# Two per-batch LoRA residual layers with split-precision matmuls

A Trainium2 kernel in raw Bass, and a series of changes to it. Each change is traced through the code, then its result is given.

The kernel takes 8 batches of 512 tokens whose 2048 features are cut into C = 16 chunks of 128 partitions. For each batch it forms h = x + A0·(B0·x), held as the pair `h_hi` and `h_lo`, and then 16 output tiles of h + W·h + B1·(A1·h), each accumulated in `y_ps[u]` from three high/low products per chunk and one low-rank matmul, after which the vector engine adds h. While the tensor engine works on batch b, the scalar and vector engines split weights and prepare batch b + 1 in the other `h_hi`/`h_lo` pair, and the sync engine issues the loads and stores. Counting semaphores order the engines: `lo_done` rises by 16 per batch, 8 from `x_step` and 8 from `h_split`, while `main_done` is set to 1 at the start and rises by 1 per closed tile.

## The reference

~~~python
import numpy as np
import jax
import jax.numpy as jnp
def _softmax(x, axis=-1):
    return jax.nn.softmax(x, axis=axis)
def _gelu(x):
    return jax.nn.gelu(x, approximate=True)
def _silu(x):
    return jax.nn.silu(x)
def _sigmoid(x):
    return jax.nn.sigmoid(x)
def _layernorm(x, axis=-1, eps=1e-05):
    m = jnp.mean(x, axis=axis, keepdims=True)
    v = jnp.var(x, axis=axis, keepdims=True)
    return (x - m) / jnp.sqrt(v + eps)
def _scatter_add(tgt, idx, src, axis=0):
    return tgt.at[idx].add(src)
def _segment_sum(src, seg, n):
    return jax.ops.segment_sum(src, seg, n)
kernel_name = 'mk_cond_resid_d2_seqx_r2_b44e0b'
def setup_inputs(seed: int=0):
    np.random.seed(seed)
    _w = jnp.asarray
    def _rec_inputs():
        import jax
        import jax.numpy as jnp
        _rk = jax.random.key(seed)
        x = -0.000125 + 0.9999 * jax.random.normal(jax.random.fold_in(_rk, 1), (8, 512, 2048), jnp.float32)
        _lenS = 512 - jax.random.randint(jax.random.fold_in(_rk, 7), (8,), 0, max(1, 512 // 4) + 1, jnp.int32)
        _lenS2 = 512 - jax.random.randint(jax.random.fold_in(_rk, 8), (8,), 0, max(1, 512 // 4) + 1, jnp.int32)
        itok_B_3_7 = jax.random.randint(jax.random.fold_in(_rk, 11), (8,), 3, 8, jnp.int32)
        itok_B_0_15 = jax.random.randint(jax.random.fold_in(_rk, 12), (8,), 0, 16, jnp.int32)
        return (x, itok_B_3_7, itok_B_0_15)
    x, itok_B_3_7, itok_B_0_15 = _rec_inputs()
    def _L0_cond_setup():
        import jax, jax.numpy as jnp
        import numpy as np
        RANK = 16
        ALPHA = 16.0
        SCALING = ALPHA / RANK
        N_ADAPTERS = 8
        IN_F = 2048
        OUT_F = 2048
        BATCH = 4
        SEQ = 1024
        key = jax.random.key(seed)
        kx, ka, kb, ki = jax.random.split(key, 4)
        x = jax.random.normal(kx, (BATCH, SEQ, IN_F), dtype=jnp.float32)
        A = jax.random.normal(ka, (N_ADAPTERS, OUT_F, RANK), dtype=jnp.float32) * 0.02
        B = jax.random.normal(kb, (N_ADAPTERS, RANK, IN_F), dtype=jnp.float32) * 0.02
        adapter_ids = jax.random.randint(ki, (BATCH,), 0, N_ADAPTERS, dtype=jnp.int32)
        return {'x': x, 'A': A, 'B': B, 'adapter_ids': adapter_ids}
    _L0_cond_all = _L0_cond_setup()
    _L0_cond_in = {k: v for k, v in _L0_cond_all.items() if k in ('A', 'B')}
    del _L0_cond_all
    def _L1_cond_setup():
        import jax, jax.numpy as jnp
        import numpy as np
        SCALING = 16.0 / 16
        key = jax.random.key(seed)
        k1, k2, k3, k4, k5 = jax.random.split(key, 5)
        B, S, D_IN, D_OUT, R, N_ADPT = (8, 1024, 2048, 2048, 16, 16)
        x = jax.random.normal(k1, (B, S, D_IN), dtype=jnp.float32)
        adapter_indices = jax.random.randint(k2, (B,), 0, N_ADPT, dtype=jnp.int32)
        W = jax.random.normal(k3, (D_IN, D_OUT), dtype=jnp.float32) * 0.02
        lora_A = jax.random.normal(k4, (N_ADPT, D_IN, R), dtype=jnp.float32) * 0.02
        lora_B = jax.random.normal(k5, (N_ADPT, R, D_OUT), dtype=jnp.float32) * 0.02
        return {'x': x, 'adapter_indices': adapter_indices, 'W': W, 'lora_A': lora_A, 'lora_B': lora_B}
    _L1_cond_all = _L1_cond_setup()
    _L1_cond_in = {k: v for k, v in _L1_cond_all.items() if k in ('W', 'lora_A', 'lora_B')}
    del _L1_cond_all
    return {'x': x, 'itok_B_3_7': itok_B_3_7, 'itok_B_0_15': itok_B_0_15, 'L0_cond_A': _L0_cond_in['A'], 'L0_cond_B': _L0_cond_in['B'], 'L1_cond_W': _L1_cond_in['W'], 'L1_cond_lora_A': _L1_cond_in['lora_A'], 'L1_cond_lora_B': _L1_cond_in['lora_B']}
def reference(x, itok_B_3_7, itok_B_0_15, L0_cond_A, L0_cond_B, L1_cond_W, L1_cond_lora_A, L1_cond_lora_B):
    import jax
    import jax.numpy as jnp
    def _L0_cond_ref(x, A, B, adapter_ids):
        import jax, jax.numpy as jnp
        import numpy as np
        RANK = 16
        ALPHA = 16.0
        SCALING = ALPHA / RANK
        N_ADAPTERS = 8
        IN_F = 2048
        OUT_F = 2048
        BATCH = 4
        SEQ = 1024
        B_sel = B[adapter_ids]
        A_sel = A[adapter_ids]
        Bx = jnp.einsum('bni,bri->bnr', x, B_sel)
        out = jnp.einsum('bnr,bor->bno', Bx, A_sel)
        return out * SCALING
    def _L1_cond_ref(x, adapter_indices, W, lora_A, lora_B):
        import jax, jax.numpy as jnp
        import numpy as np
        SCALING = 16.0 / 16
        base_out = jnp.einsum('bsi,io->bso', x, W)
        A = lora_A[adapter_indices]
        Bm = lora_B[adapter_indices]
        xr = jnp.einsum('bsi,bir->bsr', x, A)
        lora_out = jnp.einsum('bsr,bro->bso', xr, Bm)
        return base_out + lora_out * SCALING
    x = x + _L0_cond_ref(x, L0_cond_A, L0_cond_B, itok_B_3_7)
    x = x + _L1_cond_ref(x, itok_B_0_15, L1_cond_W, L1_cond_lora_A, L1_cond_lora_B)
    return x
_drawn_inputs = setup_inputs
def setup_inputs(seed=0):
    import zlib
    import numpy as np
    out = dict(_drawn_inputs(seed))
    spreads = {}
    factors = {}
    for name, (base, spread) in spreads.items():
        noise = np.random.default_rng([zlib.crc32(name.encode()), seed]).standard_normal(out[name].shape)
        drawn = base * np.exp(spread * noise) if base else spread * noise
        out[name] = jnp.asarray(drawn.astype(out[name].dtype))
    for name, factor in factors.items():
        out[name] = (out[name] * factor).astype(out[name].dtype)
    return out
~~~

## The kernel

This version passes the check below.

~~~python
from contextlib import ExitStack
import concourse.bass as bass
from concourse import mybir
F32 = mybir.dt.float32
F32R = mybir.dt.float32r
I32 = mybir.dt.int32
ALU = mybir.AluOpType
P = 128
def lora_residual_program(nc, xT, ids0, ids1, A0, A0n, B0, W, A1, B1, yT):
    NB = ids0.shape[1]
    NA0, R, D = A0.shape
    NA1 = B1.shape[0]
    C = D // P
    N = xT.shape[3]
    HALF = C // 2
    REP = P // R
    BANDS = 4
    BAND = P // BANDS
    LEAD = 9
    with ExitStack() as ctx:
        def sb(name, shape, dt=F32):
            return ctx.enter_context(nc.sbuf_tensor(name, shape, dt))
        def pb(name, shape):
            return ctx.enter_context(nc.psum_tensor(name, shape, F32))
        def sem(name):
            return ctx.enter_context(nc.semaphore(name))
        h_hi = [sb(f"h_hi{i}", [P, C, N], F32R) for i in range(2)]
        h_lo = [sb(f"h_lo{i}", [P, C, N], F32R) for i in range(2)]
        w_raw = [sb(f"w_raw{i}", [P, C + 1, P]) for i in range(2)]
        w_hi = [sb(f"w_hi{i}", [P, C + 1, P], F32R) for i in range(2)]
        w_lo = [sb(f"w_lo{i}", [P, C, P], F32R) for i in range(2)]
        xh = [sb(f"xh{i}", [P, 2, N]) for i in range(2)]
        b_raw = sb("b_raw", [P, C, R])
        a1_raw = sb("a1_raw", [P, C, R])
        a0_raw = sb("a0_raw", [P, C, R])
        lr_stk = [sb(f"lr_stk{i}", [P, 2, 2, 2, 2, R], F32R) for i in range(2)]
        a0_rep = [sb(f"a0_rep{i}", [P, 2, REP, R]) for i in range(2)]
        g_stk = sb("g_stk", [P, 2, 2, 2, R], F32R)
        a_raw = [sb(f"a_raw{i}", [P, 2 * P]) for i in range(2)]
        a_stk = [sb(f"a_stk{i}", [P, 2 * P], F32R) for i in range(2)]
        bx_stk = sb("bx_stk", [P, N], F32R)
        xr_stk = sb("xr_stk", [P, N], F32R)
        y_out = [sb(f"y_out{i}", [P, N]) for i in range(2)]
        ids = sb("ids", [1, 2, NB], I32)
        y_ps = [pb(f"y_ps{i}", [P, N]) for i in range(2)]
        hd_ps = pb("hd_ps", [P, 2, N])
        lr_ps = pb("lr_ps", [P, N])
        g_ps = pb("g_ps", [P, R])
        ids_loaded = sem("ids_loaded")
        w_loaded = [sem(f"w_loaded{i}") for i in range(2)]
        x_loaded = [sem(f"x_loaded{i}") for i in range(2)]
        a_loaded = [sem(f"a_loaded{i}") for i in range(2)]
        b_loaded = sem("b_loaded")
        a1_loaded = sem("a1_loaded")
        a0_loaded = sem("a0_loaded")
        y_stored = [sem(f"y_stored{i}") for i in range(2)]
        w_hi_done = sem("w_hi_done")
        w_lo_done = sem("w_lo_done")
        main_done = sem("main_done")
        y_hi_added = sem("y_hi_added")
        y_done = sem("y_done")
        a0_rep_done = sem("a0_rep_done")
        lr_hi_done = sem("lr_hi_done")
        x_hi_done = sem("x_hi_done")
        prep_mm_done = sem("prep_mm_done")
        a_hi_done = sem("a_hi_done")
        a_lo_done = sem("a_lo_done")
        x_joined = sem("x_joined")
        hd_done = sem("hd_done")
        h_added = sem("h_added")
        h_hi_done = sem("h_hi_done")
        lo_done = sem("lo_done")
        g_hi_done = sem("g_hi_done")
        g_lo_done = sem("g_lo_done")
        bx_hi_done = sem("bx_hi_done")
        bx_lo_done = sem("bx_lo_done")
        bx_done = sem("bx_done")
        xr_done = sem("xr_done")
        xr_hi_done = sem("xr_hi_done")
        xr_lo_done = sem("xr_lo_done")
        xr_stacked = sem("xr_stacked")
        lr_zeroed = sem("lr_zeroed")
        g_zeroed = sem("g_zeroed")
        block = ctx.enter_context(nc.Block())
        def two(chunk):
            return bass.ds(chunk, 2)
        @block.sync
        def _(sp):
            sp.dma_start(ids[:, 0, :], ids0).then_inc(ids_loaded, 16)
            sp.dma_start(ids[:, 1, :], ids1).then_inc(ids_loaded, 16)
            sp.wait_ge(ids_loaded, 32)
            def id0(b):
                return sp.value_load(ids[0:1, 0, bass.ds(b, 1)], min_val=0, max_val=NA0 - 1)
            def id1(b):
                return sp.value_load(ids[0:1, 1, bass.ds(b, 1)], min_val=0, max_val=NA1 - 1)
            def rows_rep(dst, src):
                return dst, src.unsqueeze(0).broadcast_to([REP, R, src.shape[-1]])
            def load_w(b, j, u, a1, first=False):
                if not first:
                    sp.wait_ge(w_lo_done, b * C + j - 1)
                sp.dma_start(w_raw[u][:, 0:C, :], W[bass.ds(j, 1), :, :, :].rearrange("a p c n -> (a p) c n")
                             ).then_inc(w_loaded[u], 16)
                dst, src = rows_rep(w_raw[u][:, C, :], B1[bass.ds(a1, 1), :, bass.ds(j * P, P)]
                                    .rearrange("a r n -> (a r) n"))
                sp.dma_start(dst, src).then_inc(w_loaded[u], 16)
            def load_x(bp, j, u, first=False):
                if not first:
                    sp.wait_ge(lo_done, bp * C + j - 1)
                sp.dma_start(xh[u][:, :, :], xT[bass.ds(bp * HALF + j, 1), :, :, :]
                             .rearrange("a p c n -> (a p) c n")).then_inc(x_loaded[u], 16)
            def load_a(bp, k, u, a0, first=False):
                if not first:
                    sp.wait_ge(a_lo_done, bp * HALF + k - 1)
                dst, src = rows_rep(a_raw[u][:, :], A0[bass.ds(a0, 1), :, bass.ds(k * 2 * P, 2 * P)]
                                    .rearrange("a r n -> (a r) n"))
                sp.dma_start(dst, src).then_inc(a_loaded[u], 16)
            def load_low_rank(bp, a0, a1, first=False):
                if not first:
                    sp.wait_ge(prep_mm_done, bp * HALF)
                for dst, src, a, loaded in ((b_raw, B0, a0, b_loaded), (a1_raw, A1, a1, a1_loaded),
                                            (a0_raw, A0n, a0, a0_loaded)):
                    sp.dma_start(dst[:, :, :], src[bass.ds(a, 1), :, :, :].rearrange("a p c r -> (a p) c r")
                                 ).then_inc(loaded, 16)
            def store_y(s, u):
                sp.wait_ge(y_done, s + 1)
                sp.dma_start(yT[bass.ds(s, 1), :, :].rearrange("a p n -> (a p) n"), y_out[u][:, :]
                             ).then_inc(y_stored[u], 16)
            for u in range(2):
                sp.sem_inc(y_stored[u], 1)
            a0, a1 = id0(0), id1(0)
            load_low_rank(0, a0, a1, first=True)
            for u in range(2):
                load_x(0, u, u, first=True)
            with sp.Fori(1, HALF // 2) as jj:
                for u in range(2):
                    load_x(0, 2 * jj + u, u)
            for u in range(2):
                load_w(0, u, u, a1, first=True)
            for u in range(2):
                load_a(0, u, u, a0, first=True)
            with sp.Fori(1, HALF // 2) as kk:
                for u in range(2):
                    load_a(0, 2 * kk + u, u, a0)
            def batch(b, prep=True, first=False):
                a1_now = id1(b)
                if prep:
                    a0, a1 = id0(b + 1), id1(b + 1)
                    load_low_rank(b + 1, a0, a1)
                def slot(jj, u, kind):
                    j = 2 * jj + u
                    if not (first and isinstance(j, int) and j < 2):
                        load_w(b, j, u, a1_now)
                    if kind == "x":
                        load_x(b + 1, j, u)
                    elif kind == "h":
                        load_a(b + 1, j - HALF, u, a0)
                    if not (first and isinstance(j, int) and j < 3):
                        store_y(b * C + j - 3, 1 - u)
                ahead = 2 if first else 0
                for jj in range(ahead):
                    for u in range(2):
                        slot(jj, u, "x")
                if prep:
                    with sp.Fori(ahead, HALF // 2) as jj:
                        for u in range(2):
                            slot(jj, u, "x")
                    with sp.Fori(HALF // 2, HALF) as jj:
                        for u in range(2):
                            slot(jj, u, "h")
                else:
                    with sp.Fori(0, HALF) as jj:
                        for u in range(2):
                            slot(jj, u, None)
            batch(0, first=True)
            with sp.Fori(1, NB - 1) as b:
                batch(b)
            batch(NB - 1, prep=False)
            for s in range(NB * C - 3, NB * C):
                store_y(s, s % 2)
            for u in range(2):
                sp.wait_ge(y_stored[u], 16 * (NB * C // 2) + 1)
        @block.scalar
        def _(act):
            def split_w(s, u, first=False):
                act.wait_ge(w_loaded[u], (s - u) * 16 + 32)
                if not first:
                    act.wait_ge(main_done, s)
                act.copy(w_hi[u][:, :, :], w_raw[u][:, :, :]).then_inc(w_hi_done, 1)
            def x_step(bp, par, j, u, first=False):
                if not first:
                    act.wait_ge(prep_mm_done, bp * HALF + j - 1)
                for which, (raw, loaded) in enumerate(((b_raw, b_loaded), (a1_raw, a1_loaded))):
                    act.wait_ge(loaded, bp * 16 + 16)
                    last = act.copy(lr_stk[u][:, :, which, :, 0, :],
                                    raw[:, two(2 * j), :].unsqueeze(2).broadcast_to([P, 2, 2, R]))
                last.then_inc(lr_hi_done, 1)
                act.wait_ge(a0_loaded, bp * 16 + 16)
                act.copy(a0_rep[u][:, :, :, :],
                         a0_raw[:, two(2 * j), :].unsqueeze(2).broadcast_to([P, 2, REP, R])
                         ).then_inc(a0_rep_done, 1)
                act.wait_ge(x_loaded[u], (bp * HALF + j - u) * 8 + 16)
                act.copy(h_hi[par][:, two(2 * j), :], xh[u][:, :, :]).then_inc(x_hi_done, 1)
            def bx_split(bp):
                act.wait_ge(prep_mm_done, (bp + 1) * HALF)
                act.copy(bx_stk[0:P // 2, :], lr_ps[0:P // 2, :]).then_inc(bx_hi_done, 1)
                act.copy(g_stk[:, 1, :, 0, :], g_ps[:, :].unsqueeze(1).broadcast_to([P, 2, R])
                         ).then_inc(g_hi_done, 1)
                act.wait_ge(bx_lo_done, bp + 1)
                act.copy(bx_stk[P // 2:P, :], bx_stk[0:P // 2, :].bitcast(F32)).then_inc(bx_done, 1)
            def a_split(bp, j, u, first=False):
                n = bp * HALF + j - HALF
                act.wait_ge(a_loaded[u], (n - u) * 8 + 16)
                if not first:
                    act.wait_ge(hd_done, n - 1)
                act.copy(a_stk[u][:, :], a_raw[u][:, :]).then_inc(a_hi_done, 1)
            def h_split(bp, par, j, u):
                k = j - HALF
                act.wait_ge(h_added, bp * HALF + k + 1)
                act.copy(h_hi[par][:, two(2 * k), :], xh[u][:, :, :]).then_inc(h_hi_done, 1)
            def xr_split(b):
                act.wait_ge(xr_done, b + 1)
                act.copy(xr_stk[P // 2:P, :], lr_ps[P // 2:P, :]).then_inc(xr_hi_done, 1)
                act.wait_ge(xr_lo_done, b + 1)
                act.copy(xr_stk[0:P // 2, :], xr_stk[P // 2:P, :].bitcast(F32)).then_inc(xr_stacked, 1)
            for u in range(2):
                x_step(0, 0, u, u, first=True)
            with act.Fori(1, HALF // 2) as jj:
                for u in range(2):
                    x_step(0, 0, 2 * jj + u, u)
            for u in range(2):
                split_w(u, u, first=True)
            bx_split(0)
            for u in range(2):
                a_split(0, HALF + u, u, first=True)
                h_split(0, 0, HALF + u, u)
            xr_split(0)
            with act.Fori(HALF // 2 + 1, HALF) as jj:
                for u in range(2):
                    a_split(0, 2 * jj + u, u)
                    h_split(0, 0, 2 * jj + u, u)
            def batch(b, par, prep=True, first=False):
                def x_slot(j, u, w_split=True):
                    if w_split:
                        split_w(b * C + j + 1, 1 - u)
                    x_step(b + 1, 1 - par, j, u)
                if not first:
                    xr_split(b)
                    if prep:
                        act.wait_ge(xr_lo_done, b + 1)
                if not prep:
                    split_w(b * C + 1, 1)
                    with act.Fori(1, HALF) as jj:
                        for u in range(2):
                            split_w(b * C + 2 * jj + u, u)
                    return
                if first:
                    x_slot(0, 0, w_split=False)
                    x_slot(1, 1)
                with act.Fori(1 if first else 0, HALF // 2) as jj:
                    for u in range(2):
                        x_slot(2 * jj + u, u)
                bx_split(b + 1)
                with act.Fori(HALF // 2, HALF) as jj:
                    for u in range(2):
                        j = 2 * jj + u
                        a_split(b + 1, j, u)
                        split_w(b * C + j + 1, 1 - u)
                        h_split(b + 1, 1 - par, j, u)
            batch(0, 0, first=True)
            batch(1, 1)
            with act.Fori(1, NB // 2 - 1) as pair:
                for par in range(2):
                    batch(2 * pair + par, par)
            batch(NB - 2, 0)
            batch(NB - 1, 1, prep=False)
        @block.vector
        def _(dve):
            def split_w(s, u):
                dve.wait_ge(w_hi_done, s + 1)
                dve.tensor_tensor(w_hi[u][P // 2:P, C, :], w_raw[u][P // 2:P, C, :],
                                  w_hi[u][P // 2:P, C, :].bitcast(F32), ALU.subtract)
                dve.tensor_tensor(w_lo[u][:, :, :], w_raw[u][:, 0:C, :],
                                  w_hi[u][:, 0:C, :].bitcast(F32), ALU.subtract).then_inc(w_lo_done, 1)
            def x_step(bp, par, j, u):
                dve.wait_ge(lr_hi_done, bp * HALF + j + 1)
                for which, raw in enumerate((b_raw, a1_raw)):
                    dve.tensor_tensor(lr_stk[u][:, :, which, :, 1, :],
                                      raw[:, two(2 * j), :].unsqueeze(2).broadcast_to([P, 2, 2, R]),
                                      lr_stk[u][:, :, which, :, 0, :].bitcast(F32), ALU.subtract)
                dve.wait_ge(x_hi_done, bp * HALF + j + 1)
                dve.tensor_tensor(h_lo[par][:, two(2 * j), :], xh[u][:, :, :],
                                  h_hi[par][:, two(2 * j), :].bitcast(F32), ALU.subtract).then_inc(lo_done, 1)
            def bx_split(bp):
                dve.wait_ge(bx_hi_done, bp + 1)
                dve.tensor_tensor(bx_stk[BAND:2 * BAND, :], lr_ps[BAND:2 * BAND, :],
                                  bx_stk[BAND:2 * BAND, :].bitcast(F32), ALU.subtract).then_inc(bx_lo_done, 1)
                dve.wait_ge(g_hi_done, bp + 1)
                dve.tensor_tensor(g_stk[P // 2:P, 1, :, 0, :],
                                  g_ps[P // 2:P, :].unsqueeze(1).broadcast_to([P // 2, 2, R]),
                                  g_stk[P // 2:P, 1, :, 0, :].bitcast(F32), ALU.subtract).then_inc(g_lo_done, 1)
                dve.wait_ge(g_lo_done, bp + 1)
                dve.memset(g_ps[:, :], 0.0)
            def join_x(bp, par, j, u):
                k = j - HALF
                dve.wait_ge(lo_done, bp * C + HALF)
                dve.tensor_tensor(xh[u][:, :, :], h_hi[par][:, two(2 * k), :].bitcast(F32),
                                  h_lo[par][:, two(2 * k), :].bitcast(F32), ALU.add).then_inc(x_joined, 1)
            def a_split(bp, j, u):
                dve.wait_ge(a_hi_done, bp * HALF + j - HALF + 1)
                dve.tensor_tensor(a_stk[u][P // 2:P, :], a_raw[u][P // 2:P, :],
                                  a_stk[u][P // 2:P, :].bitcast(F32), ALU.subtract).then_inc(a_lo_done, 1)
            def h_split(bp, par, j, u):
                k = j - HALF
                n = bp * HALF + k
                dve.wait_ge(x_joined, n + 1)
                dve.wait_ge(hd_done, n + 1)
                dve.tensor_tensor(xh[u][:, :, :], hd_ps[:, :, :], xh[u][:, :, :], ALU.add).then_inc(h_added, 1)
                dve.wait_ge(h_hi_done, n + 1)
                dve.tensor_tensor(h_lo[par][:, two(2 * k), :], xh[u][:, :, :],
                                  h_hi[par][:, two(2 * k), :].bitcast(F32), ALU.subtract).then_inc(lo_done, 1)
            def xr_split(b):
                dve.wait_ge(xr_hi_done, b + 1)
                dve.tensor_tensor(xr_stk[3 * BAND:P, :], lr_ps[3 * BAND:P, :],
                                  xr_stk[3 * BAND:P, :].bitcast(F32), ALU.subtract).then_inc(xr_lo_done, 1)
                dve.wait_ge(xr_lo_done, b + 1)
                dve.memset(lr_ps[:, :], 0.0).then_inc(lr_zeroed, 1)
            def finish_y(b, par, j, u):
                s = b * C + j
                dve.wait_ge(main_done, s + 2)
                dve.wait_ge(y_stored[u], (s - u) * 8 + 1)
                one = bass.ds(j, 1)
                dve.tensor_tensor(y_out[u][:, :], y_ps[u][:, :],
                                  h_hi[par][:, one, :].rearrange("p a n -> p (a n)").bitcast(F32),
                                  ALU.add).then_inc(y_hi_added, 1)
                dve.wait_ge(y_hi_added, s + 1)
                dve.tensor_tensor(y_out[u][:, :], y_out[u][:, :],
                                  h_lo[par][:, one, :].rearrange("p a n -> p (a n)").bitcast(F32),
                                  ALU.add).then_inc(y_done, 1)
            dve.memset(g_ps[:, :], 0.0)
            dve.memset(lr_ps[:, :], 0.0).then_inc(lr_zeroed, 1)
            dve.memset(g_stk[:, :, :, :, :].bitcast(F32), 0.0).then_inc(g_zeroed, 1)
            for u in range(2):
                x_step(0, 0, u, u)
            with dve.Fori(1, HALF // 2) as jj:
                for u in range(2):
                    x_step(0, 0, 2 * jj + u, u)
            for u in range(2):
                split_w(u, u)
            bx_split(0)
            for u in range(2):
                a_split(0, HALF + u, u)
                join_x(0, 0, HALF + u, u)
                h_split(0, 0, HALF + u, u)
            xr_split(0)
            with dve.Fori(HALF // 2 + 1, HALF) as jj:
                for u in range(2):
                    j = 2 * jj + u
                    a_split(0, j, u)
                    join_x(0, 0, j, u)
                    h_split(0, 0, j, u)
            def batch(b, par, prep=True, first=False):
                def x_slot(j, u, w_split=True):
                    if w_split:
                        split_w(b * C + j + 1, 1 - u)
                    x_step(b + 1, 1 - par, j, u)
                    finish_y(b, par, j, u)
                if not first:
                    xr_split(b)
                if not prep:
                    with dve.Fori(0, HALF - 1) as jj:
                        for u in range(2):
                            j = 2 * jj + u
                            split_w(b * C + j + 1, 1 - u)
                            finish_y(b, par, j, u)
                    split_w(b * C + C - 1, 1)
                    for j in range(C - 2, C):
                        finish_y(b, par, j, j % 2)
                    return
                if first:
                    x_slot(0, 0, w_split=False)
                    x_slot(1, 1)
                with dve.Fori(1 if first else 0, HALF // 2) as jj:
                    for u in range(2):
                        x_slot(2 * jj + u, u)
                bx_split(b + 1)
                with dve.Fori(HALF // 2, HALF) as jj:
                    for u in range(2):
                        j = 2 * jj + u
                        a_split(b + 1, j, u)
                        join_x(b + 1, 1 - par, j, u)
                        split_w(b * C + j + 1, 1 - u)
                        h_split(b + 1, 1 - par, j, u)
                        finish_y(b, par, j, u)
            batch(0, 0, first=True)
            batch(1, 1)
            with dve.Fori(1, NB // 2 - 1) as pair:
                for par in range(2):
                    batch(2 * pair + par, par)
            batch(NB - 2, 0)
            batch(NB - 1, 1, prep=False)
        @block.tensor
        def _(pe):
            def low_rank_in(bp, par, j, u):
                pe.wait_ge(lr_zeroed, bp + 1)
                pe.wait_ge(lo_done, bp * C + j + 1)
                for c in range(2):
                    cols = lr_stk[u][:, c, :, :, :, :].rearrange("p w d s r -> p (w d s r)")
                    for x in (h_hi[par], h_lo[par]):
                        pe.matmul(lr_ps[:, :], cols,
                                  x[:, bass.ds(2 * j + c, 1), :].rearrange("p a n -> p (a n)"),
                                  start=False, stop=False, skip_group_check=True)
                pe.wait_ge(a0_rep_done, bp * HALF + j + 1)
                for c in range(2):
                    last = pe.matmul(g_ps[:, :], a0_rep[u][:, c, :, :].rearrange("p a r -> p (a r)"),
                                     a1_raw[:, bass.ds(2 * j + c, 1), :].rearrange("p a r -> p (a r)"),
                                     start=False, stop=False, skip_group_check=True)
                last.then_inc(prep_mm_done, 1)
            def low_rank_join(bp):
                pe.wait_ge(bx_done, bp + 1)
                pe.wait_ge(g_lo_done, bp + 1)
                pe.matmul(lr_ps[:, :], g_stk[:, :, :, :, :].rearrange("p w d s r -> p (w d s r)"), bx_stk[:, :],
                          start=False, stop=True, skip_group_check=True).then_inc(xr_done, 1)
            def h_delta(bp, j, u, first=False):
                n = bp * HALF + j - HALF
                pe.wait_ge(bx_done, bp + 1)
                pe.wait_ge(a_lo_done, n + 1)
                if not first:
                    pe.wait_ge(h_added, n)
                for c in range(2):
                    last = pe.matmul(hd_ps[:, c, :], a_stk[u][:, c * P:(c + 1) * P], bx_stk[:, :],
                                     start=True, stop=True)
                last.then_inc(hd_done, 1)
            def main(b, par, j, u, chunks):
                for c in chunks:
                    if c == 0:
                        pe.wait_ge(w_lo_done, b * C + j + 1)
                    for w, h in ((w_hi, h_hi), (w_hi, h_lo), (w_lo, h_hi)):
                        pe.matmul(y_ps[u][:, :], w[u][:, c, :], h[par][:, c, :],
                                  start=(c == 0 and w is w_hi and h is h_hi), stop=False)
            def low_rank_out(b, u):
                pe.wait_ge(xr_stacked, b + 1)
                pe.matmul(y_ps[u][:, :], w_hi[u][:, C, :], xr_stk[:, :], start=False, stop=True
                          ).then_inc(main_done, 1)
            def slot(b, par, j, u):
                pe.wait_ge(lo_done, (b + 1) * C - 1)
                main(b, par, j, u, range(C - 2))
                pe.wait_ge(lo_done, (b + 1) * C)
                main(b, par, j, u, range(C - 2, C))
                low_rank_out(b, u)
            def batch(b, par, prep=True, first=False):
                if not prep:
                    with pe.Fori(0, HALF) as jj:
                        for u in range(2):
                            slot(b, par, 2 * jj + u, u)
                    return
                if first:
                    for done, steps in ((2, (0, 1)), (3, (2, 3))):
                        slot(b, par, done, done % 2)
                        for j in steps:
                            low_rank_in(b + 1, 1 - par, j, j % 2)
                with pe.Fori(2 if first else 0, HALF // 2) as jj:
                    for u in range(2):
                        slot(b, par, 2 * jj + u, u)
                        low_rank_in(b + 1, 1 - par, 2 * jj + u, u)
                with pe.Fori(HALF // 2, HALF) as jj:
                    for u in range(2):
                        j = 2 * jj + u
                        main(b, par, j, u, range(LEAD))
                        h_delta(b + 1, j, u)
                        main(b, par, j, u, range(LEAD, C))
                        low_rank_out(b, u)
                low_rank_join(b + 1)
            pe.sem_inc(main_done, 1)
            with pe.Fori(0, HALF // 2) as jj:
                for u in range(2):
                    low_rank_in(0, 0, 2 * jj + u, u)
            low_rank_join(0)
            h_delta(0, HALF, 0, first=True)
            for k in range(HALF):
                if k + 1 < HALF:
                    h_delta(0, HALF + k + 1, (k + 1) % 2)
                pe.wait_ge(lo_done, HALF + k + 1)
                for u in range(2):
                    main(0, 0, u, u, (2 * k, 2 * k + 1))
            for u in range(2):
                low_rank_out(0, u)
            batch(0, 0, first=True)
            batch(1, 1)
            with pe.Fori(1, NB // 2 - 1) as pair:
                for par in range(2):
                    batch(2 * pair + par, par)
            batch(NB - 2, 0)
            batch(NB - 1, 1, prep=False)
_INS = ["xT", "ids0", "ids1", "A0", "A0n", "B0", "W", "A1", "B1"]
def kernel(x, itok_B_3_7, itok_B_0_15, L0_cond_A, L0_cond_B, L1_cond_W, L1_cond_lora_A, L1_cond_lora_B):
    import numpy as np
    import concourse.bacc as bacc
    from concourse.bass_utils import run_bass_kernel_spmd
    nb, n, d = x.shape
    c = d // P
    a0, b0, w, a1, b1 = (np.asarray(v) for v in (L0_cond_A, L0_cond_B, L1_cond_W, L1_cond_lora_A,
                                                 L1_cond_lora_B))
    r = a0.shape[2]
    laid = {
        "xT": np.asarray(x).transpose(0, 2, 1).reshape(nb, c // 2, 2, P, n).transpose(0, 1, 3, 2, 4)
                           .reshape(nb * c // 2, P, 2, n),
        "ids0": np.asarray(itok_B_3_7).reshape(1, nb),
        "ids1": np.asarray(itok_B_0_15).reshape(1, nb),
        "A0": a0.transpose(0, 2, 1),
        "A0n": a0.reshape(-1, c, P, r).transpose(0, 2, 1, 3),
        "B0": b0.reshape(-1, r, c, P).transpose(0, 3, 2, 1),
        "W": w.reshape(c, P, c, P).transpose(2, 1, 0, 3),
        "A1": a1.reshape(-1, c, P, r).transpose(0, 2, 1, 3),
        "B1": b1,
    }
    nc = bacc.Bacc("TRN2", target_bir_lowering=False, num_devices=1)
    arrays, args = {}, []
    for name in _INS:
        a = np.ascontiguousarray(laid[name])
        arrays[f"in_{name}"] = a
        args.append(nc.dram_tensor(f"in_{name}", a.shape, mybir.dt.from_np(a.dtype), kind="ExternalInput").ap())
    out = nc.dram_tensor("out_y", (nb * c, P, n), F32, kind="ExternalOutput").ap()
    lora_residual_program(nc, *args, out)
    got = run_bass_kernel_spmd(nc, [arrays], core_ids=[0]).results[0]["out_y"]
    return np.ascontiguousarray(got.reshape(nb, d, n).transpose(0, 2, 1))
~~~

## The check

Each version is built for the chip and then run in the instruction-level simulator with its race detector on. The run must end, and the outputs must be finite and agree with the reference within bounds. A version can fail by a data race (a PSUM bank conflict among them), a semaphore race, a deadlock, NaN or inf, wrong values, a read of memory that it has not written, or a refusal by the build. The simulator fills memory that was never written with NaN and refuses most reads of bytes that still belong to an earlier tile.

## Change 1, to the kernel above

~~~diff
--- before.py
+++ after.py
@@ -442,7 +442,6 @@
                 pe.matmul(y_ps[u][:, :], w_hi[u][:, C, :], xr_stk[:, :], start=False, stop=True
                           ).then_inc(main_done, 1)
             def slot(b, par, j, u):
-                pe.wait_ge(lo_done, (b + 1) * C - 1)
                 main(b, par, j, u, range(C - 2))
                 pe.wait_ge(lo_done, (b + 1) * C)
                 main(b, par, j, u, range(C - 2, C))
~~~

The edit removes from `slot` the wait for `lo_done` at `(b + 1) * C - 1`, leaving only the later wait before the last two chunks. Two things are to be checked: whether the `w_lo_done` wait in `main` places a batch's first reads of chunk `C - 3` after `h_split` has written it in `h_hi` and `h_lo`, and whether the remaining `lo_done` wait covers chunks `C - 2` and `C - 1`.

`main` waits at chunk 0 of batch b's first tile for `w_lo_done` at `b * C + 1`. That count comes from `split_w(b * C, 0)`, issued by the vector engine in `batch(b - 1)` at j = 15, ahead of that pass's `h_split`. Chunks 12 and 13 are k = 6, written in the pass j = 14, where the `h_lo` subtract first waits for the scalar engine's `h_hi_done`. Five vector instructions lie between that subtract and the counting one: two in `finish_y`, then `a_split`, `join_x` and the first of `split_w`. That first one starts at partition `P // 2` and the counting one at partition 0. The Trainium skill (VectorE: DVE Perf Modes) models a Vector instruction whose SBUF input starts in another quadrant than the last one read as held: it starts only when every earlier Vector instruction has finished. Chunk 13 is therefore in place. Batch 0 has the prologue's `lo_done` wait, which asks for 16 at k = 7.

Each batch adds 16 to `lo_done`, and the sixteenth increment belongs to the `h_split` of k = 7, which writes chunks 14 and 15. The remaining wait at `(b + 1) * C` needs that increment, so `range(C - 2, C)` reads finished data. Later tiles of the batch follow the same wait.

Verdict: it passes the check.

Result: the version passed the check.

## Change 2, on top of change 1

~~~diff
--- before.py
+++ after.py
@@ -326,7 +326,7 @@
                 dve.memset(lr_ps[:, :], 0.0).then_inc(lr_zeroed, 1)
             def finish_y(b, par, j, u):
                 s = b * C + j
-                dve.wait_ge(main_done, s + 2)
+                dve.wait_ge(main_done, s + 1)
                 dve.wait_ge(y_stored[u], (s - u) * 8 + 1)
                 one = bass.ds(j, 1)
                 dve.tensor_tensor(y_out[u][:, :], y_ps[u][:, :],
@@ -447,6 +447,8 @@
                 main(b, par, j, u, range(C - 2, C))
                 low_rank_out(b, u)
             def batch(b, par, prep=True, first=False):
+                if not first:
+                    pe.wait_ge(lo_done, (b + 1) * C - 1)
                 if not prep:
                     with pe.Fori(0, HALF) as jj:
                         for u in range(2):
~~~

The edit lowers the `main_done` count awaited in `finish_y` from `s + 2` to `s + 1` and adds a `lo_done` wait at the head of each non-first tensor-engine `batch`. Two things are to be checked: whether `finish_y` reads `y_ps[u]` only after `low_rank_out` has closed slot `s`, and whether the new `lo_done` count is reached without tensor-engine work queued behind it.

`pe.sem_inc(main_done, 1)` sets `main_done` to 1 before any tile, and `low_rank_out` adds 1 per tile. A count of `s + 1` therefore means that s tiles are closed, numbers 0 to s - 1. For s = 0 the wait asks for 1, and `y_stored[0]` also starts at 1, so both waits in `finish_y(0, 0, 0, 0)` pass at once. The last wait on tensor work ahead of it is `hd_done` at 8, from the `h_delta` issued before the k = 6 `main` calls. The chunk 14 and 15 matmuls into `y_ps[0]` start once the last prologue `h_split` raises `lo_done` to 16. The vector engine then runs `x_step(1, 1, 0, 0)` and reads `y_ps[0]` with nothing ordering the two.

The head wait for `(b + 1) * C - 1` needs `h_split` up to j = 14, hence the `h_delta` of j = 14, which the tensor engine issued in `batch(b - 1)`. That wait can be met.

`y_ps[0]` is 512 fp32 per partition, one bank. The Trainium skill (PSUM — Partial Sum Buffer) names simultaneous tensor write and vector read there a collision, and the sum is unfinished.

Verdict: it fails with a data race.

Result: the version failed with a data race.

~~~text
PsumBankConflict: PSUM bank conflict (core 0): DVE READ(y_ps0) and the earlier PE WRITE(y_ps0) both use PSUM bank 0, partitions 0-31, and nothing orders them: the earlier instruction is PE instruction #155 and engine DVE is only synchronized with PE instructions through #137. Two engines may not access one 2048-byte PSUM bank within the same 32-partition quadrant at the same time, reads included and whether or not their bytes overlap (here partitions 0-127 on PE and 0-127 on DVE): the bank is one single-ported RAM per partition and the hardware does not arbitrate. On trn2 the NEFF runs to completion and NRT reports TRAINIUM_NC_ERROR_TYPE_PSUM_COLLISION (NRT_EXEC_COMPLETED_WITH_ERR, code 1004), a colliding read can return corrupted data and a colliding Activation or DVE write is mostly dropped; measured for every pairing of a PE write, an Activation read or write and a DVE read or write in one block, clean across quadrants and across banks. Order the two with a semaphore wait, or put them on different banks. (neuron-cc's scheduler fences such pairs, in a pass concourse does not run; Tile serializes the accesses to each PSUM bank.)
[cut]
~~~

## Change 3, to the kernel above

~~~diff
--- before.py
+++ after.py
@@ -454,8 +454,9 @@
                             slot(b, par, 2 * jj + u, u)
                     return
                 if first:
-                    for done, steps in ((2, (0, 1)), (3, (2, 3))):
-                        slot(b, par, done, done % 2)
+                    low_rank_in(b + 1, 1 - par, 0, 0)
+                    for j, steps in ((2, (1, 2)), (3, (3,))):
+                        slot(b, par, j, j % 2)
                         for j in steps:
                             low_rank_in(b + 1, 1 - par, j, j % 2)
                 with pe.Fori(2 if first else 0, HALF // 2) as jj:
@@ -474,16 +475,16 @@
             with pe.Fori(0, HALF // 2) as jj:
                 for u in range(2):
                     low_rank_in(0, 0, 2 * jj + u, u)
+            h_delta(0, HALF, 0, first=True)
             low_rank_join(0)
-            h_delta(0, HALF, 0, first=True)
             for k in range(HALF):
                 if k + 1 < HALF:
-                    h_delta(0, HALF + k + 1, (k + 1) % 2)
+                    h_delta(0, HALF + k + 1, (k + 1) % 2, first=(k == 0))
                 pe.wait_ge(lo_done, HALF + k + 1)
                 for u in range(2):
                     main(0, 0, u, u, (2 * k, 2 * k + 1))
-            for u in range(2):
-                low_rank_out(0, u)
+                    if k + 1 == HALF:
+                        low_rank_out(0, u)
             batch(0, 0, first=True)
             batch(1, 1)
             with pe.Fori(1, NB // 2 - 1) as pair:
~~~

The edit moves tensor-engine calls in the prologue and in the first `batch`, and passes `first=True` to the second `h_delta`, which skips its `h_added` wait. Two things are to be checked: whether that `h_delta` overwrites `hd_ps` only after `h_split` has read the previous product, and whether the `low_rank_in` calls moved ahead of `slot` wait on nothing that those slots must first produce.

The second `h_delta` is j = 9, n = 1, and it still waits for `a_lo_done` at 2. The vector prologue issues `a_split(0, 8, 0)`, `join_x`, `h_split(0, 0, 8, 0)` and only then `a_split(0, 9, 1)`, which gives the second count. Inside that `h_split`, the add reading `hd_ps` raises `h_added`; the scalar engine waits for it before raising `h_hi_done`, and the vector engine waits for `h_hi_done` before going on. So `a_lo_done` at 2 follows the finished read. The first `h_delta`, now ahead of `low_rank_join(0)`, needs `bx_done` and `a_lo_done` at 1, which rest on the eight earlier `low_rank_in` calls.

`low_rank_in` j = 0 now precedes tile 2. It needs `lr_zeroed` at 2, from the prologue's `xr_split`, and `lo_done` at 17 and `a0_rep_done` at 9, from an `x_step` whose scalar half needs `prep_mm_done` at 7. Step j = 2 now precedes tile 3. Its `lo_done` of 19 follows `finish_y` of tile 1 and `split_w(3, 1)`, which need `main_done` at 3, and its scalar half needs `prep_mm_done` at 9, from step 0. Neither waits for its tile.

Verdict: it passes the check.

Result: the version passed the check.

## Change 4, on top of change 3

~~~diff
--- before.py
+++ after.py
@@ -479,7 +479,7 @@
             low_rank_join(0)
             for k in range(HALF):
                 if k + 1 < HALF:
-                    h_delta(0, HALF + k + 1, (k + 1) % 2, first=(k == 0))
+                    h_delta(0, HALF + k + 1, (k + 1) % 2)
                 pe.wait_ge(lo_done, HALF + k + 1)
                 for u in range(2):
                     main(0, 0, u, u, (2 * k, 2 * k + 1))
~~~

The edit drops the `first=(k == 0)` argument, so the prologue's second `h_delta` again waits for `h_added`. Two things are to be checked: whether `h_added` can reach 1 using only tensor-engine work issued before that wait, with `low_rank_join(0)` now after the first `h_delta`, and whether that count means that `h_split` has finished reading `hd_ps` before it is overwritten.

The second `h_delta` is j = 9 with n = 1, so it waits for `h_added` at 1. That increment comes from the vector engine's `h_split(0, 0, 8, 0)`, which waits for `x_joined` at 1 and `hd_done` at 1. `x_joined` needs `lo_done` at 8 from the prologue's `x_step` calls, and `hd_done` comes from the first `h_delta`, issued earlier. Between the two stands `low_rank_join(0)`, which waits for `bx_done` and `g_lo_done` at 1. Both come from `bx_split(0)`, which rests on `prep_mm_done` at 8 from the eight `low_rank_in` calls. No tensor instruction behind the wait is needed, so the count is reached.

The `then_inc(h_added, 1)` sits on the `tensor_tensor` whose inputs are `hd_ps[:, :, :]` and `xh[u]`, both chunks at once, and it is the only reader of `hd_ps`. It fires when that instruction completes. The new product starts after `h_added` reaches 1, so product 0 has been consumed. For each later k the call waits for `h_added` at k + 1, one count per product already written.

Verdict: it passes the check.

Result: the version passed the check.

## Change 5, on top of change 1

~~~diff
--- before.py
+++ after.py
@@ -70,6 +70,7 @@
         h_added = sem("h_added")
         h_hi_done = sem("h_hi_done")
         lo_done = sem("lo_done")
+        g_done = sem("g_done")
         g_hi_done = sem("g_hi_done")
         g_lo_done = sem("g_lo_done")
         bx_hi_done = sem("bx_hi_done")
@@ -116,7 +117,8 @@
                 sp.dma_start(dst, src).then_inc(a_loaded[u], 16)
             def load_low_rank(bp, a0, a1, first=False):
                 if not first:
-                    sp.wait_ge(prep_mm_done, bp * HALF)
+                    sp.wait_ge(lo_done, bp * C - HALF)
+                    sp.wait_ge(g_done, bp)
                 for dst, src, a, loaded in ((b_raw, B0, a0, b_loaded), (a1_raw, A1, a1, a1_loaded),
                                             (a0_raw, A0n, a0, a0_loaded)):
                     sp.dma_start(dst[:, :, :], src[bass.ds(a, 1), :, :, :].rearrange("a p c r -> (a p) c r")
@@ -194,15 +196,12 @@
                     last = act.copy(lr_stk[u][:, :, which, :, 0, :],
                                     raw[:, two(2 * j), :].unsqueeze(2).broadcast_to([P, 2, 2, R]))
                 last.then_inc(lr_hi_done, 1)
-                act.wait_ge(a0_loaded, bp * 16 + 16)
-                act.copy(a0_rep[u][:, :, :, :],
-                         a0_raw[:, two(2 * j), :].unsqueeze(2).broadcast_to([P, 2, REP, R])
-                         ).then_inc(a0_rep_done, 1)
                 act.wait_ge(x_loaded[u], (bp * HALF + j - u) * 8 + 16)
                 act.copy(h_hi[par][:, two(2 * j), :], xh[u][:, :, :]).then_inc(x_hi_done, 1)
             def bx_split(bp):
                 act.wait_ge(prep_mm_done, (bp + 1) * HALF)
                 act.copy(bx_stk[0:P // 2, :], lr_ps[0:P // 2, :]).then_inc(bx_hi_done, 1)
+                act.wait_ge(g_done, bp + 1)
                 act.copy(g_stk[:, 1, :, 0, :], g_ps[:, :].unsqueeze(1).broadcast_to([P, 2, R])
                          ).then_inc(g_hi_done, 1)
                 act.wait_ge(bx_lo_done, bp + 1)
@@ -298,8 +297,6 @@
                 dve.tensor_tensor(g_stk[P // 2:P, 1, :, 0, :],
                                   g_ps[P // 2:P, :].unsqueeze(1).broadcast_to([P // 2, 2, R]),
                                   g_stk[P // 2:P, 1, :, 0, :].bitcast(F32), ALU.subtract).then_inc(g_lo_done, 1)
-                dve.wait_ge(g_lo_done, bp + 1)
-                dve.memset(g_ps[:, :], 0.0)
             def join_x(bp, par, j, u):
                 k = j - HALF
                 dve.wait_ge(lo_done, bp * C + HALF)
@@ -326,7 +323,7 @@
                 dve.memset(lr_ps[:, :], 0.0).then_inc(lr_zeroed, 1)
             def finish_y(b, par, j, u):
                 s = b * C + j
-                dve.wait_ge(main_done, s + 2)
+                dve.wait_ge(main_done, s + 1)
                 dve.wait_ge(y_stored[u], (s - u) * 8 + 1)
                 one = bass.ds(j, 1)
                 dve.tensor_tensor(y_out[u][:, :], y_ps[u][:, :],
@@ -336,7 +333,6 @@
                 dve.tensor_tensor(y_out[u][:, :], y_out[u][:, :],
                                   h_lo[par][:, one, :].rearrange("p a n -> p (a n)").bitcast(F32),
                                   ALU.add).then_inc(y_done, 1)
-            dve.memset(g_ps[:, :], 0.0)
             dve.memset(lr_ps[:, :], 0.0).then_inc(lr_zeroed, 1)
             dve.memset(g_stk[:, :, :, :, :].bitcast(F32), 0.0).then_inc(g_zeroed, 1)
             for u in range(2):
@@ -406,15 +402,17 @@
                 for c in range(2):
                     cols = lr_stk[u][:, c, :, :, :, :].rearrange("p w d s r -> p (w d s r)")
                     for x in (h_hi[par], h_lo[par]):
-                        pe.matmul(lr_ps[:, :], cols,
-                                  x[:, bass.ds(2 * j + c, 1), :].rearrange("p a n -> p (a n)"),
-                                  start=False, stop=False, skip_group_check=True)
-                pe.wait_ge(a0_rep_done, bp * HALF + j + 1)
-                for c in range(2):
-                    last = pe.matmul(g_ps[:, :], a0_rep[u][:, c, :, :].rearrange("p a r -> p (a r)"),
-                                     a1_raw[:, bass.ds(2 * j + c, 1), :].rearrange("p a r -> p (a r)"),
-                                     start=False, stop=False, skip_group_check=True)
+                        last = pe.matmul(lr_ps[:, :], cols,
+                                         x[:, bass.ds(2 * j + c, 1), :].rearrange("p a n -> p (a n)"),
+                                         start=False, stop=False, skip_group_check=True)
                 last.then_inc(prep_mm_done, 1)
+            def low_rank_square(bp):
+                pe.wait_ge(a0_loaded, bp * 16 + 16)
+                pe.wait_ge(a1_loaded, bp * 16 + 16)
+                for c in range(C):
+                    last = pe.matmul(g_ps[:, :], a0_raw[:, c, :].unsqueeze(1).broadcast_to([P, REP, R]),
+                                     a1_raw[:, c, :], start=(c == 0), stop=(c == C - 1))
+                last.then_inc(g_done, 1)
             def low_rank_join(bp):
                 pe.wait_ge(bx_done, bp + 1)
                 pe.wait_ge(g_lo_done, bp + 1)
@@ -447,16 +445,21 @@
                 main(b, par, j, u, range(C - 2, C))
                 low_rank_out(b, u)
             def batch(b, par, prep=True, first=False):
+                if not first:
+                    pe.wait_ge(lo_done, (b + 1) * C - 1)
                 if not prep:
                     with pe.Fori(0, HALF) as jj:
                         for u in range(2):
                             slot(b, par, 2 * jj + u, u)
                     return
                 if first:
+                    low_rank_square(b + 1)
                     for done, steps in ((2, (0, 1)), (3, (2, 3))):
                         slot(b, par, done, done % 2)
                         for j in steps:
                             low_rank_in(b + 1, 1 - par, j, j % 2)
+                else:
+                    low_rank_square(b + 1)
                 with pe.Fori(2 if first else 0, HALF // 2) as jj:
                     for u in range(2):
                         slot(b, par, 2 * jj + u, u)
@@ -470,6 +473,7 @@
                         low_rank_out(b, u)
                 low_rank_join(b + 1)
             pe.sem_inc(main_done, 1)
+            low_rank_square(0)
             with pe.Fori(0, HALF // 2) as jj:
                 for u in range(2):
                     low_rank_in(0, 0, 2 * jj + u, u)
~~~

The edit computes `g_ps` in a new `low_rank_square` straight from `a0_raw` and `a1_raw`, signalled by `g_done`, adds a batch-level `lo_done` wait, and lowers the `main_done` count in `finish_y`. Two things are to be checked: whether `load_low_rank` overwrites `b_raw`, `a1_raw` and `a0_raw` only after their last readers, and whether `finish_y` reads `y_ps[u]` only after slot `s` is complete.

`load_low_rank(bp)` now waits for `lo_done` at `bp * C - HALF` and `g_done` at `bp`. The first is 8 past batch bp - 1's start, when its eight `x_step` calls have read `b_raw` and `a1_raw` on both engines; the second closes `low_rank_square(bp - 1)`, the reader of `a0_raw` and `a1_raw`. The reload is ordered.

`main_done` starts at 1, so `finish_y` at `s + 1` asks for only s closed tiles and may read `y_ps[u]` while tile s accumulates. That is a fault, but it shows only when the program executes.

`a0_raw` is `[P, C, R]`, so `a0_raw[:, c, :]` is 16 elements of step 1 per partition. `.unsqueeze(1).broadcast_to([P, REP, R])` puts 8 repeats of step 0 in front. After element 15 the address returns to element 0, so no single step describes 128 columns and the two free dimensions cannot merge. A stationary operand takes one free dimension; `lr_stk` and `g_stk` are contiguous and flattened to one. `low_rank_square(0)` is met while the instructions are being built, before anything runs, so the build refuses it.

Verdict: the build refuses it.

Result: the version was refused by the build.

~~~text
AssertionError: matmul: the stationary operand (lhsT) lowers to [[256, 128], [0, 8], [1, 16]], which must be a [K, M] pattern with exactly one free dimension (got 3 dims including the partition dim); slice or rearrange lhsT so its free dims merge (the compiler back end: "RHS AP can only have one free dimension")
  line 526, in kernel: lora_residual_program(nc, *args, out)
  line 397, in lora_residual_program: @block.tensor
  line 476, in _: low_rank_square(0)
  line 413, in low_rank_square: last = pe.matmul(g_ps[:, :], a0_raw[:, c, :].unsqueeze(1).broadcast_to([P, REP, R]),
~~~
